# A change to a kernel

A Trainium2 kernel in raw Bass. Each change is traced through the code before it is run; then its result is given, and at the end why.

## The inputs

The reference program's inputs, by name, type and shape:

~~~text
x: float32 [16, 512, 384]
adj: float32 [16, 512, 512]
L0_gnn_Wq: float32 [384, 384]
L0_gnn_bq: float32 [384]
L0_gnn_Wk: float32 [384, 384]
L0_gnn_bk: float32 [384]
L0_gnn_Wv: float32 [384, 384]
L0_gnn_bv: float32 [384]
L0_gnn_beta: float32 []
L1_gnn_Wq: float32 [384, 384]
L1_gnn_Wk: float32 [384, 384]
L1_gnn_Wv: float32 [384, 384]
L1_gnn_bv: float32 [384]
L1_gnn_Wo: float32 [384, 384]
L1_gnn_bo: float32 [384]
~~~

## The kernel

This version passes the check below.

~~~python
from contextlib import ExitStack
import concourse.bass as bass
from concourse import mybir
F32 = mybir.dt.float32
F32R = mybir.dt.float32r
ACT = mybir.ActivationFunctionType
ALU = mybir.AluOpType
AX = mybir.AxisListType
B, N, D, H = 16, 512, 384, 12
HD = D // H
P = 128
NT = N // P
DT = D // P
HC = P // HD
STEPS = DT
QUADS = P // HD
UNITS = HC * NT
RING = 3
TURNS = NT - 1
HALVES = 2
PARTS = 1 + HALVES
GRAPHS = 2 * B
def layer_of(g):
    return g // B
def chunk(s):
    return s // DT, s % DT
def in_step(g, c, t):
    g0, a0 = chunk(DT * g + c - 1)
    g1, a1 = chunk(DT * g + c + 1)
    out = []
    if t == 0:
        out += [("zero", g, c)]
    if t == 1:
        out += [("qk", g1, 2 * a1)]
    if t == 2:
        out += [("qk", g1, 2 * a1 + 1)]
    if t == 3:
        out += [("spread", g0, a0)]
        out += [("tp", g, HC * c + j) for j in range(HC)]
    if layer_of(g) == 0:
        more = {
            (0, 0): [("v", g, 2)],
            (0, 3): [("v", g, 3)],
            (1, 1): [("post", g - 1, 0), ("post", g - 1, 1)],
            (1, 2): [("post", g - 1, 2), ("post", g - 1, 3)],
            (1, 3): [("hT", g + 1, i) for i in range(DT)],
            (2, 0): [("v", g + 1, 0)],
            (2, 3): [("v", g + 1, 1)],
        }
    else:
        more = {
            (0, 1): [("v", g, 2)],
            (0, 3): [("v", g, 3)],
            (1, 1): [("post", g - 1, 0), ("post", g - 1, 1)],
            (1, 2): [("post", g - 1, 2)],
            (1, 3): [("hT", g + 1, i) for i in range(DT)],
            (2, 0): [("post", g - 1, 3)],
            (2, 1): [("v", g + 1, 0)],
            (2, 3): [("v", g + 1, 1)],
        }
    return [x for x in out + more.get((c, t), []) if exists(*x)]
def exists(kind, g, i):
    return 0 <= g < GRAPHS and (layer_of(g) == 1 or kind not in ("zero", "spread"))
def step_before(g, c, t):
    n = (DT * g + c) * NT + t - 1
    return in_step(*chunk(n // NT), n % NT) if n >= 0 else []
def pv_in_step(g, c, t):
    if t == TURNS:
        return None
    s = DT * g + c - (2 if t == 0 else 1)
    return (*chunk(s), (2, 0, 1)[t]) if s >= 0 else None
OPENING = [("hT", 0, i) for i in range(DT)] + [("qk", 0, 0), ("qk", 0, 1), ("v", 0, 0), ("v", 0, 1)]
CLOSING = [("spread", GRAPHS - 1, DT - 1)] + [("post", GRAPHS - 1, i) for i in range(NT)]
def ring_places():
    steps = [x for g in range(GRAPHS) for c in range(STEPS) for t in range(NT) for x in in_step(g, c, t)]
    slot, replaces, held = {}, {}, [None] * RING
    for n, x in enumerate(OPENING + steps + CLOSING):
        slot[x], replaces[x] = n % RING, held[n % RING]
        held[n % RING] = x
    return slot, replaces
ROUNDINGS = {(B - 1, 1, 0): 2, (B - 1, 1, 2): 0, (B - 1, 2, 1): 1}
SPLITS = {(B - 1, 1, 1): 2, (B - 1, 1, 3): 0, (B - 1, 2, 1): 1}
def two_layers(nc, x, adj, weights, bq, bk, bv, bo, beta, x1, out, mem):
    scale = float(HD) ** -0.5, float(D) ** -0.5
    q_scale, s_scale = (-scale[0], scale[1] / 2), (1.0, -2.0)
    masked = 2.0 ** 56
    slot, replaces = ring_places()
    m = mem
    per_graph = {"qk": 2 * DT, "hT": DT, "v": NT, "post": NT, "zero": DT, "spread": DT, "tp": HC * DT}
    x_in, x_out = (x, x1), (x1, out)
    with ExitStack() as ctx:
        def sem(name):
            return ctx.enter_context(nc.semaphore(name))
        raw_in = [[sem(f"raw_in_{n}_{layer}") for n in "qkv"] for layer in range(2)]
        small_in, bv_in, bo_in, wo_in = sem("small_in"), [sem("bv_in_0"), sem("bv_in_1")], sem("bo_in"), sem("wo_in")
        weights_high, weights_split = [sem(f"high_{n}") for n in "qkv"], [sem(f"split_{n}") for n in "qkv"]
        x_first, x_loaded, res_loaded, x_stored = sem("x_first"), sem("x_loaded"), sem("res_loaded"), sem("x_stored")
        adj_loaded = [sem("adj_loaded_0"), sem("adj_loaded_1")]
        moved = [[[sem(f"moved_{c}_{half}_{layer}") for half in range(HALVES)] for c in range(DT)] for layer in range(2)]
        pv_ready, pv_done = sem("pv_ready"), sem("pv_done")
        const_set, ident_cleared, small_done = sem("const_set"), sem("ident_cleared"), sem("small_done")
        scores_ready, scores_done, exp_done, turned = sem("scores_ready"), sem("scores_done"), sem("exp_done"), sem("turned")
        ready = {k: sem(f"{k}_ready") for k in per_graph}
        done = {k: sem(f"{k}_done") for k in per_graph}
        recip_dve, recip_done, keep_step, ksum_done = sem("recip_dve"), sem("recip_done"), sem("keep_step"), sem("ksum_done")
        v_added, biassum_done, part_done = sem("v_added"), sem("biassum_done"), sem("part_done")
        stats_done, mv_done, rstd_step, h_done = sem("stats_done"), sem("mv_done"), sem("rstd_step"), sem("h_done")
        hT_high, mask_done, bias_done = sem("hT_high"), sem("mask_done"), sem("bias_done")
        res_added, bo_added = sem("res_added"), sem("bo_added")
        block = ctx.enter_context(nc.Block())
        LOADS, MOVES = 16, 16 * QUADS * QUADS // HALVES
        def nth(kind, g, i):
            return per_graph[kind] * (g - B if kind in ("zero", "spread") else g) + i + 1
        def tokens(dram):
            return dram.rearrange("(t p) n -> p t n", p=P)
        def steps():
            return [(g, c, t) for g in range(GRAPHS) for c in range(STEPS) for t in range(NT)]
        @block.sync
        def _(sp):
            def load_weight(layer, n):
                sp.dma_start(m.raw[layer][n], weights[layer][n].rearrange("(t p) n -> p t n", p=P)).then_inc(raw_in[layer][n], 16)
            def load_row(dst, row, signal):
                sp.dma_start(dst[:], row.rearrange("(a n) -> a n", a=1).to_broadcast([P, D])).then_inc(signal, 16)
            def move(g, c):
                s = DT * g + c
                sp.wait_ge(turned, TURNS * (s + 1))
                for half in range(HALVES):
                    if s:
                        sp.wait_ge(pv_ready, PARTS * (s - 1) + half + 2)
                    for n in range(QUADS):
                        for a in (half, half + HALVES):
                            to = (a - half + n) % QUADS
                            sp.dma_start(m.pk[HD * to:HD * (to + 1), a], m.pt[HD * a:HD * (a + 1), s % 2, to]).then_inc(moved[layer_of(g)][c][half], 16)
            sp.dma_start(m.xin[:], tokens(x[0])).then_inc(x_first, 16)
            sp.dma_start(m.beta[:], beta.rearrange("(a n) -> a n", a=1).to_broadcast([P, 1])).then_inc(small_in, 16)
            sp.dma_start(m.bq[:], bq).then_inc(small_in, 16)
            sp.dma_start(m.bk[:], bk).then_inc(small_in, 16)
            for n in range(3):
                load_weight(0, n)
            load_row(m.bva, bv[0], bv_in[0])
            load_row(m.bvx, bv[1], bv_in[1])
            for g in range(GRAPHS):
                for c in range(STEPS):
                    move(g, c)
                    if (g, c) == (B - 2, 2):
                        load_weight(1, 2)
                    if (g, c) == (B - 1, 0):
                        for n, last in ((0, 2), (1, 0)):
                            sp.wait_ge(weights_split[last], 2)
                            load_weight(1, n)
                        sp.wait_ge(v_added, NT * B)
                        load_row(m.bva, bo, bo_in)
                    if (g, c) == (B, 1):
                        sp.wait_ge(res_added, NT * B)
                        sp.dma_start(m.wo[:], weights[1][3].rearrange("(t p) n -> p t n", p=P)).then_inc(wo_in, 16)
        @block.tensor
        def _(pe):
            halves = [(t, x, y) for t in range(DT) for x, y in ((0, 0), (0, 1), (1, 0))]
            def scores(g, c, t):
                s = DT * g + c
                if t == 0:
                    pe.wait_ge(done["qk"], nth("qk", g, 2 * c + 1))
                if s or t:
                    pe.wait_ge(scores_done, UNITS * s + HC * t)
                for j in range(HC):
                    rows = slice(HD * j, HD * (j + 1))
                    mm = nc.tensor.matmul(m.sc[:, j, :], m.q[rows, s % 2, P * t:P * (t + 1)], m.k[rows, s % 2, :], start=True, stop=True)
                mm.then_inc(scores_ready, 1)
            def item(kind, g, i):
                to = m.ring[:, slot[kind, g, i], :]
                if replaces[kind, g, i]:
                    pe.wait_ge(done[replaces[kind, g, i][0]], nth(*replaces[kind, g, i]))
                if kind == "tp":
                    s, j = DT * g + i // HC, i % HC
                    pe.wait_ge(exp_done, UNITS * s + HC * TURNS + j + 1)
                    for n in range(QUADS):
                        mm = nc.tensor.transpose(to[:, P * n:P * (n + 1)], m.s[:, TURNS % 2, j, P * n:P * (n + 1)], m.ident[:])
                if kind == "hT":
                    pe.wait_ge(h_done, NT * (g + 1))
                    for t in range(NT):
                        mm = nc.tensor.transpose(to[:, P * t:P * (t + 1)], m.xin[:, t, P * i:P * (i + 1)], m.ident[:])
                if kind == "qk":
                    pe.wait_ge(done["hT"], nth("hT", g, DT - 1))
                    if i < 2 and g % B == 0:
                        pe.wait_ge(weights_split[i], layer_of(g) + 1)
                    w, a = (m.wq, m.wk)[i % 2], i // 2
                    for n, (t, x, y) in enumerate(halves):
                        mm = nc.tensor.matmul(to, w[y][:, t, P * a:P * (a + 1)], m.hT[x][:, t, :], start=n == 0, stop=n == 3 * DT - 1)
                if kind == "v":
                    if i == 0:
                        pe.wait_ge(done["hT"], nth("hT", g, DT - 1))
                        if g % B == 0:
                            pe.wait_ge(weights_split[2], layer_of(g) + 1)
                    for n, (t, x, y) in enumerate(halves):
                        mm = nc.tensor.matmul(to[:, 0:D], m.hT[x][:, t, P * i:P * (i + 1)], m.wv[y][:, t, :], start=n == 0, stop=n == 3 * DT - 1)
                if kind == "zero":
                    at = (g + i) % 2
                    pe.wait_ge(ksum_done, nth("zero", g, i))
                    for t in range(NT):
                        mm = nc.tensor.matmul(to[:, HC * t:HC * (t + 1)], m.q[:, at, P * t:P * (t + 1)], m.ksum[:, at, :], start=True, stop=True)
                if kind == "spread":
                    pe.wait_ge(recip_done, nth("spread", g, i))
                    for t in range(NT):
                        mm = nc.tensor.transpose(to[:, P * t:P * (t + 1)], m.rwide[:, t, :], m.ident[:])
                if kind == "post":
                    if i == 0:
                        pe.wait_ge(pv_done, DT * (g + 1))
                        if g == B:
                            pe.wait_ge(wo_in, 16)
                    for t in range(DT):
                        o = m.oT[:, t, P * i:P * (i + 1)]
                        if layer_of(g):
                            mm = nc.tensor.matmul(to[:, 0:D], o, m.wo[:, t, :], start=t == 0, stop=t == DT - 1)
                        else:
                            mm = nc.tensor.transpose(to[:, P * t:P * (t + 1)], o, m.ident[:])
                mm.then_inc(ready[kind], 1)
            def pv(g, c, part):
                s = DT * g + c
                v = m.v[:, g % 2]
                if part == 0:
                    if c == 0:
                        pe.wait_ge(v_added, NT * (g + 1))
                    if s:
                        pe.wait_ge(pv_done, s)
                    pe.wait_ge(done["tp"], nth("tp", g, HC * c + HC - 1))
                else:
                    pe.wait_ge(moved[layer_of(g)][c][part - 1], MOVES * (g % B + 1))
                    quads = slice(part - 1, QUADS, HALVES)
                for n in range(QUADS):
                    for j in range(HC):
                        to = m.out[HD * j:HD * (j + 1), :]
                        if part == 0:
                            to, p = to[:, TURNS * P:N], m.pl[:, j, P * n:P * (n + 1)]
                        else:
                            to = to.rearrange("p (t a e) -> p t a e", a=QUADS, e=HD)[:, 0:TURNS, quads]
                            p = m.pk[:, quads, j].rearrange("p a (i t e) -> p i t a e", i=QUADS, e=HD)[:, n]
                        mm = nc.tensor.matmul(to, v[:, n, P * c + HD * j:P * c + HD * (j + 1)], p, start=n == 0, stop=n == QUADS - 1)
                mm.then_inc(pv_ready, 1)
            pe.wait_ge(const_set, m.consts)
            for x in OPENING:
                item(*x)
            scores(0, 0, 0)
            for g, c, t in steps():
                n = (DT * g + c) * NT + t + 1
                if n < GRAPHS * DT * NT:
                    scores(*chunk(n // NT), n % NT)
                for x in in_step(g, c, t):
                    if x[0] == "qk":
                        item(*x)
                if pv_in_step(g, c, t):
                    pv(*pv_in_step(g, c, t))
                for x in in_step(g, c, t):
                    if x[0] != "qk":
                        item(*x)
            pv(GRAPHS - 1, DT - 2, HALVES)
            pv(GRAPHS - 1, DT - 1, 0)
            for x in CLOSING:
                if x[0] == "post" and x[2] == 0:
                    pv(GRAPHS - 1, DT - 1, 1)
                    pv(GRAPHS - 1, DT - 1, 2)
                item(*x)
        @block.vector
        def _(dve):
            def scores(g, c, t):
                layer, b = layer_of(g), g % B
                s = DT * g + c
                at = s % 2
                if t == 0 and s - 2 >= DT * B:
                    dve.wait_ge(recip_done, s - DT * B - 1)
                if c == 0:
                    if layer == 0:
                        dve.wait_ge(bias_done, NT * b + t + 1)
                    elif t == 0:
                        dve.wait_ge(adj_loaded[1], LOADS * (b + 1))
                if s or t > 1:
                    if t == 1:
                        dve.wait_ge(ready["tp"], HC * s)
                    else:
                        dve.wait_ge(turned, TURNS * s + max(t - 1, 0))
                dve.wait_ge(scores_ready, NT * s + t + 1)
                for j in range(HC):
                    nc.vector.tensor_tensor_reduce(out=m.s[:, t % 2, j, :], in0=m.sc[:, j, :], in1=m.bias[g % 2][:, t, :],
                                                   scale=s_scale[layer], scalar=3.0e38, op0=ALU.add, op1=ALU.min,
                                                   accum_out=m.nmax[at][:, t, j:j + 1]).then_inc(scores_done, 1)
            def turn(g, c, t):
                s = DT * g + c
                if t == 0 and s >= 2:
                    g2, a2 = chunk(s - 2)
                    for half in range(HALVES):
                        dve.wait_ge(moved[layer_of(g2)][a2][half], MOVES * (g2 % B + 1))
                dve.wait_ge(exp_done, UNITS * s + HC * (t + 1))
                to = m.pt[:, s % 2].rearrange("p a j (i t e) -> p (j i) a t e", i=NT, e=HD)[:, :, :, t, :]
                nc.vector.transpose(out=to, in_=m.s[:, t % 2].rearrange("p j (i a e) -> p (j i) a e", a=QUADS, e=HD)).then_inc(turned, 1)
            def recip(g, c):
                s = DT * g + c
                dve.wait_ge(exp_done, UNITS * (s + 1))
                nc.vector.reciprocal(m.recip[g % 2][:, :, HC * c:HC * (c + 1)], m.sums[s % 2][:]).then_inc(recip_dve, 1)
            def item(kind, g, i):
                frm = m.ring[:, slot[kind, g, i], :]
                if kind == "hT":
                    dve.wait_ge(hT_high, nth("hT", g, i))
                    nc.vector.scalar_tensor_tensor(out=m.hT[1][:, i, :], in0=frm, scalar=0.0, in1=m.hT[0][:, i, :].bitcast(F32),
                                                   op0=ALU.add, op1=ALU.subtract).then_inc(done["hT"], 1)
                if kind == "zero":
                    b = g - B
                    if i == 0:
                        dve.wait_ge(part_done, 6 * (b + 1))
                        nc.vector.tensor_reduce(m.biassum[:, :, 0], m.eighth[:], AX.X, ALU.add).then_inc(biassum_done, 1)
                        dve.wait_ge(biassum_done, b + 1)
                    dve.wait_ge(ready["zero"], nth("zero", g, i))
                    nc.vector.tensor_tensor(m.rowsum[(g + i) % 2][:], frm[:, 0:UNITS].rearrange("p (t j) -> p t j", t=NT),
                                            m.biassum[:].to_broadcast([P, NT, HC]), ALU.add).then_inc(done["zero"], 1)
                if kind == "post":
                    dve.wait_ge(ready["post"], nth("post", g, i))
                    if layer_of(g):
                        if i == 0:
                            dve.wait_ge(bo_added, g - B + 1)
                        nc.vector.tensor_tensor(m.res[:, i, :], frm[:, 0:D], m.res[:, i, :], ALU.add).then_inc(done["post"], 1)
                    else:
                        if i == 0:
                            dve.wait_ge(recip_dve, DT * (g + 1))
                        if i == 0 and g or i == 3:
                            dve.wait_ge(res_added, NT * g + i // 3)
                        nc.vector.tensor_tensor(m.onorm[:, i % 3, :].rearrange("p (h e) -> p h e", h=H),
                                                frm[:, 0:D].rearrange("p (h e) -> p h e", h=H),
                                                m.recip[g % 2][:, i, :].rearrange("p (h o) -> p h o", o=1).to_broadcast([P, H, HD]),
                                                ALU.mult).then_inc(done["post"], 1)
            def scale_out(g, c):
                if c == 0:
                    dve.wait_ge(ready["post"], nth("post", g - 1, NT - 1))
                dve.wait_ge(done["spread"], nth("spread", g, c))
                dve.wait_ge(pv_ready, PARTS * (DT * g + c + 1))
                nc.vector.tensor_tensor(m.oT[:, c, :], m.out[:], m.rspread[:], ALU.mult).then_inc(pv_done, 1)
            def stats(g, tiles):
                if tiles[0] == 0:
                    if g:
                        dve.wait_ge(x_loaded, LOADS * g)
                    else:
                        dve.wait_ge(x_first, LOADS)
                for t in tiles:
                    nc.vector.bn_stats(m.stats[:, t, :], m.xin[:, t, :]).then_inc(stats_done, 1)
            def aggregate(g):
                if g:
                    dve.wait_ge(h_done, NT * g)
                dve.wait_ge(stats_done, NT * (g + 1))
                for t in range(NT):
                    nc.vector.bn_aggr(m.mv[:, t, :], m.stats[:, t, :]).then_inc(mv_done, 1)
            def split_low(layer, n):
                w = (m.wq, m.wk, m.wv)[n]
                dve.wait_ge(weights_high[n], layer + 1)
                nc.vector.scalar_tensor_tensor(out=w[1][:], in0=m.raw[layer][n], scalar=0.0, in1=w[0][:].bitcast(F32),
                                               op0=ALU.add, op1=ALU.subtract).then_inc(weights_split[n], 1)
            dve.wait_ge(small_in, 48)
            nc.vector.tensor_scalar(m.nbeta[:], m.beta[:], -1.0, None, ALU.mult).then_inc(small_done, 1)
            nc.vector.tensor_scalar(m.bqs[:], m.bq[:], -scale[0], None, ALU.mult).then_inc(small_done, 1)
            stats(0, range(NT))
            aggregate(0)
            for n in range(3):
                split_low(0, n)
            for x in OPENING:
                if x[0] == "hT":
                    item(*x)
            for g, c, t in steps():
                s = DT * g + c
                scores(g, c, t)
                if t == 1 and s >= 2 and layer_of(chunk(s - 2)[0]):
                    scale_out(*chunk(s - 2))
                if t == 0 and s:
                    recip(*chunk(s - 1))
                for x in step_before(g, c, t):
                    item(*x)
                if t:
                    turn(g, c, t - 1)
                if g + 1 < GRAPHS:
                    if (c, t) == (0, 0):
                        stats(g + 1, (0, 1))
                    if (c, t) == (1, 0):
                        stats(g + 1, (2, 3))
                        aggregate(g + 1)
                if (g, c, t) in SPLITS:
                    split_low(1, SPLITS[g, c, t])
            recip(GRAPHS - 1, DT - 1)
            scale_out(GRAPHS - 1, DT - 2)
            scale_out(GRAPHS - 1, DT - 1)
            for x in CLOSING:
                item(*x)
        @block.scalar
        def _(act):
            def exp(g, c, t, j):
                s = DT * g + c
                if t == 0 and j == 0 and s >= 2:
                    act.wait_ge(recip_dve, s - 1)
                act.wait_ge(scores_done, UNITS * s + HC * t + j + 1)
                tile = m.s[:, t % 2, j, :]
                nc.scalar.activation(tile, tile, ACT.Exp, bias=m.nmax[s % 2][:, t, j:j + 1], scale=-1.0,
                                     accum_out=m.sums[s % 2][:, t, j:j + 1]).then_inc(exp_done, 1)
            def relu(g, tiles):
                if tiles[0] == 0:
                    act.wait_ge(rstd_step, 4 * (g + 1))
                for t in tiles:
                    nc.scalar.activation(m.xin[:, t, :], m.xin[:, t, :], ACT.Relu, bias=m.nmr[:, t:t + 1],
                                         scale=m.rstd[:, t:t + 1]).then_inc(h_done, 1)
            def round_weight(layer, n):
                w = (m.wq, m.wk, m.wv)[n]
                act.wait_ge(raw_in[layer][n], 16)
                nc.scalar.activation(w[0][:], m.raw[layer][n], ACT.Copy).then_inc(weights_high[n], 1)
            def item(kind, g, i):
                frm = m.ring[:, slot[kind, g, i], :]
                if kind == "tp":
                    s, j = DT * g + i // HC, i % HC
                    act.wait_ge(ready["tp"], nth("tp", g, i))
                    if j == 0 and s:
                        act.wait_ge(pv_ready, PARTS * (s - 1) + 1)
                    nc.scalar.activation(m.pl[:, j, :], frm, ACT.Copy).then_inc(done["tp"], 1)
                if kind == "hT":
                    act.wait_ge(ready["hT"], nth("hT", g, i))
                    nc.scalar.activation(m.hT[0][:, i, :], frm, ACT.Copy).then_inc(hT_high, 1)
                if kind == "qk":
                    act.wait_ge(ready["qk"], nth("qk", g, i))
                    a = i // 2
                    at = (g + a) % 2
                    to = (m.q, m.k)[i % 2][:, at, :]
                    if layer_of(g) == 0 and i % 2 == 0:
                        nc.scalar.activation(to, frm, ACT.Identity, bias=m.bqs[:, a:a + 1], scale=q_scale[0]).then_inc(done["qk"], 1)
                    elif layer_of(g) == 0:
                        nc.scalar.activation(to, frm, ACT.Identity, bias=m.bk[:, a:a + 1]).then_inc(done["qk"], 1)
                    elif i % 2 == 0:
                        nc.scalar.activation(to, frm, ACT.Copy, scale=q_scale[1]).then_inc(done["qk"], 1)
                    else:
                        if (g - B) * DT + a >= 2:
                            act.wait_ge(ksum_done, (g - B) * DT + a - 1)
                        nc.scalar.activation(to, frm, ACT.Copy, accum_out=m.ksum1[:, at:at + 1]).then_inc(done["qk"], 1)
                if kind == "v":
                    act.wait_ge(ready["v"], nth("v", g, i))
                    nc.scalar.activation(m.v[:, g % 2, i, :], frm[:, 0:D], ACT.Copy).then_inc(done["v"], 1)
                if kind == "spread":
                    act.wait_ge(ready["spread"], nth("spread", g, i))
                    if g == B and i == 0:
                        act.wait_ge(bias_done, NT * B)
                    else:
                        act.wait_ge(pv_done, DT * g + i)
                    nc.scalar.activation(m.rspread[:], frm, ACT.Copy).then_inc(done["spread"], 1)
            soon = ("spread", "tp", "hT")
            def copy_out(g, c):
                act.wait_ge(pv_ready, PARTS * (DT * g + c + 1))
                nc.scalar.activation(m.oT[:, c, :], m.out[:], ACT.Copy).then_inc(pv_done, 1)
            for n in range(3):
                round_weight(0, n)
            relu(0, range(NT))
            act.wait_ge(small_done, 2)
            for x in OPENING:
                item(*x)
            for g, c, t in steps():
                s = DT * g + c
                for j in range(HC):
                    if t == 1 and j == 1 and s >= 2 and layer_of(chunk(s - 2)[0]) == 0:
                        copy_out(*chunk(s - 2))
                    if j == (3, 2, 2, 1)[t]:
                        for x in step_before(g, c, t):
                            if x[0] not in soon:
                                item(*x)
                    exp(g, c, t, j)
                for x in in_step(g, c, t):
                    if x[0] in soon:
                        item(*x)
                if g + 1 < GRAPHS:
                    if (c, t) == (1, 1):
                        relu(g + 1, (0, 1))
                    if (c, t) == (1, 2):
                        relu(g + 1, (2, 3))
                if (g, c, t) in ROUNDINGS:
                    round_weight(1, ROUNDINGS[g, c, t])
            for x in CLOSING:
                item(*x)
        @block.gpsimd
        def _(pool):
            def load_x(g):
                if layer_of(g):
                    pool.wait_ge(x_stored, LOADS * (g - B + 1))
                pool.dma_start(m.xin[:], tokens(x_in[layer_of(g)][g % B])).then_inc(x_loaded, 16)
            def load_adj(g):
                pool.dma_start(m.bias[g % 2][:], tokens(adj[g % B])).then_inc(adj_loaded[layer_of(g)], 16)
            def load_residual(g):
                if g:
                    pool.wait_ge(x_stored, LOADS * g)
                pool.dma_start(m.res[:], tokens(x_in[layer_of(g)][g % B])).then_inc(res_loaded, 16)
            def store(g):
                if layer_of(g):
                    pool.wait_ge(done["post"], nth("post", g, NT - 1))
                else:
                    pool.wait_ge(res_added, NT * (g + 1))
                pool.dma_start(tokens(x_out[layer_of(g)][g % B]), m.res[:]).then_inc(x_stored, 16)
            def rstd(g):
                n = 4 * g
                pool.wait_ge(mv_done, NT * (g + 1))
                if g:
                    pool.wait_ge(h_done, NT * g)
                nc.gpsimd.tensor_tensor(m.veps[:], m.mv[:, :, 1], m.eps[:], ALU.add).then_inc(rstd_step, 1)
                pool.wait_ge(rstd_step, n + 1)
                nc.gpsimd.tensor_tensor(m.rstd[:], m.veps[:], m.neghalf[:], ALU.pow).then_inc(rstd_step, 1)
                pool.wait_ge(rstd_step, n + 2)
                nc.gpsimd.tensor_tensor(m.meanr[:], m.mv[:, :, 0], m.rstd[:], ALU.mult).then_inc(rstd_step, 1)
                pool.wait_ge(rstd_step, n + 3)
                nc.gpsimd.tensor_tensor(m.nmr[:], m.meanr[:], m.negone[:], ALU.mult).then_inc(rstd_step, 1)
            def bias(g, i):
                n = NT * g + i
                tile = m.bias[g % 2][:, i, :]
                if i == 0:
                    pool.wait_ge(adj_loaded[0], LOADS * (g + 1))
                if n:
                    pool.wait_ge(bias_done, n)
                nc.gpsimd.tensor_scalar(m.mask[:], tile, 0.0, masked, ALU.is_le, ALU.mult).then_inc(mask_done, 1)
                pool.wait_ge(mask_done, 2 * n + 1)
                nc.gpsimd.tensor_tensor(tile, tile, m.nbeta[:].to_broadcast([P, N]), ALU.mult).then_inc(mask_done, 1)
                pool.wait_ge(mask_done, 2 * n + 2)
                nc.gpsimd.tensor_tensor(tile, tile, m.mask[:], ALU.add).then_inc(bias_done, 1)
            def add_bv(g, i):
                if g % B == 0 and i == 0:
                    pool.wait_ge(bv_in[layer_of(g)], 16)
                pool.wait_ge(done["v"], nth("v", g, i))
                v = m.v[:, g % 2, i, :]
                nc.gpsimd.tensor_tensor(v, v, (m.bva, m.bvx)[layer_of(g)][:], ALU.add).then_inc(v_added, 1)
            def sum_bias(g):
                b = g - B
                if b:
                    pool.wait_ge(biassum_done, b)
                else:
                    pool.wait_ge(weights_split[1], 2)
                pool.wait_ge(adj_loaded[1], LOADS * (b + 1))
                for half in range(2):
                    tiles = slice(2 * half, 2 * half + 2)
                    n = 6 * b + 3 * half
                    frm = m.bias[g % 2][:, tiles, :]
                    nc.gpsimd.tensor_tensor(m.part[:], frm[:, :, 0:N // 2], frm[:, :, N // 2:N], ALU.add).then_inc(part_done, 1)
                    pool.wait_ge(part_done, n + 1)
                    nc.gpsimd.tensor_tensor(m.part[:, :, 0:N // 4], m.part[:, :, 0:N // 4], m.part[:, :, N // 4:N // 2], ALU.add).then_inc(part_done, 1)
                    pool.wait_ge(part_done, n + 2)
                    nc.gpsimd.tensor_tensor(m.eighth[:, tiles, :], m.part[:, :, 0:N // 8], m.part[:, :, N // 8:N // 4], ALU.add).then_inc(part_done, 1)
                    pool.wait_ge(part_done, n + 3)
            def add_residual(g, i):
                if i == 0:
                    pool.wait_ge(res_loaded, LOADS * (g + 1))
                pool.wait_ge(done["post"], nth("post", g, i))
                nc.gpsimd.tensor_tensor(m.res[:, i, :], m.res[:, i, :], m.onorm[:, i % 3, :], ALU.add).then_inc(res_added, 1)
            def add_bo(g):
                if g == B:
                    pool.wait_ge(bo_in, 16)
                pool.wait_ge(res_loaded, LOADS * (g + 1))
                nc.gpsimd.tensor_tensor(m.res[:], m.res[:], m.bva[:].rearrange("p (a n) -> p a n", a=1).to_broadcast([P, NT, D]),
                                        ALU.add).then_inc(bo_added, 1)
            def sum_k(g, a):
                at = (g + a) % 2
                pool.wait_ge(done["qk"], nth("qk", g, 2 * a + 1))
                nc.gpsimd.tensor_scalar(m.ksum[:, at, :], m.headmask[:], m.ksum1[:, at:at + 1], None, ALU.mult).then_inc(ksum_done, 1)
            def keep(g, c):
                s = DT * g + c
                n = s - DT * B
                pool.wait_ge(done["zero"], n + 1)
                pool.wait_ge(recip_dve, s + 1)
                if n:
                    pool.wait_ge(recip_done, n)
                nc.gpsimd.tensor_scalar(m.mz[:], m.nmax[s % 2][:], 0.0, None, ALU.is_equal).then_inc(keep_step, 1)
                nc.gpsimd.tensor_scalar(m.rz[:], m.rowsum[s % 2][:], 0.0, None, ALU.is_equal).then_inc(keep_step, 1)
                pool.wait_ge(keep_step, 4 * n + 2)
                nc.gpsimd.tensor_tensor(m.mz[:], m.mz[:], m.rz[:], ALU.mult).then_inc(keep_step, 1)
                pool.wait_ge(keep_step, 4 * n + 3)
                nc.gpsimd.tensor_scalar(m.mz[:], m.mz[:], -1.0, 1.0, ALU.mult, ALU.add).then_inc(keep_step, 1)
                pool.wait_ge(keep_step, 4 * n + 4)
                if n:
                    pool.wait_ge(ready["spread"], n)
                def wide(ap):
                    return ap.rearrange("p t (j o) -> p t j o", o=1).to_broadcast([P, NT, HC, HD])
                nc.gpsimd.tensor_tensor(m.rwide[:].rearrange("p t (j e) -> p t j e", e=HD), wide(m.recip[g % 2][:, :, HC * c:HC * (c + 1)]),
                                        wide(m.mz[:]), ALU.mult).then_inc(recip_done, 1)
            v_adds = ({(0, 0): (0, 1), (0, 1): (0, 2), (1, 0): (0, 3), (2, 1): (1, 0)},
                      {(0, 0): (0, 1), (0, 2): (0, 2), (1, 0): (0, 3), (2, 2): (1, 0)})
            load_adj(0)
            nc.gpsimd.memset(m.neghalf[:], -0.5).then_inc(const_set, 1)
            nc.gpsimd.memset(m.negone[:], -1.0).then_inc(const_set, 1)
            nc.gpsimd.memset(m.eps[:], 1e-5).then_inc(const_set, 1)
            nc.gpsimd.memset(m.ident[:], 0.0).then_inc(ident_cleared, 1)
            nc.gpsimd.memset(m.headmask[:], 1.0).then_inc(ident_cleared, 1)
            pool.wait_ge(ident_cleared, 2)
            nc.gpsimd.affine_select(out=m.ident[:], in_=m.ident[:], compare_op=ALU.not_equal, fill=1.0, base=0,
                                    pattern=[[-1, P]], channel_multiplier=1).then_inc(const_set, 1)
            nc.gpsimd.affine_select(out=m.headmask[:], in_=m.headmask[:], compare_op=ALU.is_ge, fill=0.0, base=0,
                                    pattern=[[-HD, HC]], channel_multiplier=1).then_inc(ident_cleared, 1)
            pool.wait_ge(ident_cleared, 3)
            nc.gpsimd.affine_select(out=m.headmask[:], in_=m.headmask[:], compare_op=ALU.is_ge, fill=0.0, base=HD - 1,
                                    pattern=[[HD, HC]], channel_multiplier=-1).then_inc(const_set, 1)
            pool.wait_ge(const_set, m.consts)
            rstd(0)
            pool.wait_ge(small_done, 2)
            bias(0, 0)
            pool.wait_ge(ready["hT"], DT)
            load_x(1)
            bias(0, 1)
            bias(0, 2)
            add_bv(0, 0)
            bias(0, 3)
            load_residual(0)
            for g, c, t in steps():
                s = DT * g + c
                layer = layer_of(g)
                if t == 1 and s - 1 >= DT * B:
                    keep(*chunk(s - 1))
                if t == 3 and DT * B <= s + 1 < DT * GRAPHS:
                    sum_k(*chunk(s + 1))
                if (c, t) in v_adds[layer] and g + v_adds[layer][c, t][0] < GRAPHS:
                    d, i = v_adds[layer][c, t]
                    add_bv(g + d, i)
                if g + 1 < GRAPHS:
                    if layer == 0 and (c, t) == (0, 0):
                        pool.wait_ge(bias_done, NT * (g + 1))
                        if g:
                            pool.wait_ge(scores_done, UNITS * DT * g)
                        load_adj(g + 1)
                    if layer and (c, t) == (1, 0):
                        pool.wait_ge(scores_done, UNITS * DT * g + UNITS)
                        load_adj(g + 1)
                    if (c, t) == (1, 0):
                        rstd(g + 1)
                    if layer_of(g + 1) == 0 and (c, t) in ((0, 3), (1, 1), (1, 2)):
                        bias(g + 1, {(0, 3): 0, (1, 1): 1, (1, 2): 2}[c, t])
                    if layer_of(g + 1) and (c, t) == (2, 2):
                        sum_bias(g + 1)
                    if g + 2 < GRAPHS and (c, t) == (2, 0):
                        pool.wait_ge(ready["hT"], nth("hT", g + 1, DT - 1))
                        load_x(g + 2)
                if g:
                    if g > 1 and (c, t) == (0, 1):
                        load_residual(g - 1)
                    if layer_of(g - 1) and (c, t) == (0, 3):
                        add_bo(g - 1)
                    if layer_of(g - 1) == 0:
                        for i in {(1, 3): (0, 1), (2, 1) if layer else (2, 0): (2, 3)}.get((c, t), ()):
                            add_residual(g - 1, i)
                    if (c, t) == ((2, 2) if layer else (2, 1)):
                        store(g - 1)
                if g + 1 < GRAPHS and layer_of(g + 1) == 0 and (c, t) == (1, 3):
                    bias(g + 1, TURNS)
            load_residual(GRAPHS - 1)
            add_bo(GRAPHS - 1)
            keep(GRAPHS - 1, DT - 1)
            store(GRAPHS - 1)
            pool.wait_ge(x_stored, LOADS * GRAPHS)
class Memory:
    def __init__(self, nc, ctx):
        def sb(name, shape, dt=F32):
            return ctx.enter_context(nc.sbuf_tensor(name, shape, dt))
        def ps(name, shape):
            return ctx.enter_context(nc.psum_tensor(name, shape, F32))
        self.consts = 5
        self.wq, self.wk, self.wv = ([sb(f"{n}{i}", [P, DT, D], F32R) for i in range(2)] for n in ("wq", "wk", "wv"))
        self.wo = sb("wo", [P, DT, D])
        self.bq, self.bqs, self.bk = sb("bq", [P, DT]), sb("bqs", [P, DT]), sb("bk", [P, DT])
        self.bva, self.bvx = sb("bva", [P, D]), sb("bvx", [P, D])
        self.beta, self.nbeta = sb("beta", [P, 1]), sb("nbeta", [P, 1])
        self.ident, self.headmask = sb("ident", [P, P]), sb("headmask", [P, HC])
        self.neghalf, self.negone, self.eps = (sb(n, [P, NT]) for n in ("neghalf", "negone", "eps"))
        self.xin, self.res = sb("xin", [P, NT, D]), sb("res", [P, NT, D])
        self.stats, self.mv = sb("stats", [P, NT, 6]), sb("mv", [P, NT, 2])
        self.veps, self.rstd, self.meanr, self.nmr = (sb(n, [P, NT]) for n in ("veps", "rstd", "meanr", "nmr"))
        self.hT = [sb(f"hT{i}", [P, DT, N], F32R) for i in range(2)]
        self.q, self.k = sb("q", [P, 2, N]), sb("k", [P, 2, N])
        self.v = sb("v", [P, 2, NT, D])
        self.bias = [sb(f"bias{i}", [P, NT, N]) for i in range(2)]
        self.biassum, room = sb("biassum", [P, NT, 1]), sb("room", [P, 2 * N + NT * N // 8])
        self.part = room[:, 0:N].rearrange("p (h n) -> p h n", h=2)
        self.rwide = room[:, N:2 * N].rearrange("p (t n) -> p t n", t=NT)
        self.eighth = room[:, 2 * N:2 * N + NT * N // 8].rearrange("p (t n) -> p t n", t=NT)
        self.mask = sb("mask", [P, N])
        self.rspread = self.mask
        self.s = sb("s", [P, 2, HC, N])
        self.pt = sb("pt", [P, 2, QUADS, HC, QUADS * TURNS * HD])
        self.raw = ([self.pt[:, 0, i].rearrange("p a (b n) -> p (a b) n", b=1)[:, 0:DT, :] for i in range(3)],
                    [room[:, 0:DT * D].rearrange("p (t n) -> p t n", t=DT)] * 3)
        self.pk, self.pl = sb("pk", [P, QUADS, HC, QUADS * TURNS * HD]), sb("pl", [P, HC, N])
        self.nmax = [sb(f"nmax{i}", [P, NT, HC]) for i in range(2)]
        self.rowsum = [sb(f"rowsum{i}", [P, NT, HC]) for i in range(2)]
        self.sums = [sb(f"sums{i}", [P, NT, HC]) for i in range(2)]
        self.mz, self.rz = sb("mz", [P, NT, HC]), sb("rz", [P, NT, HC])
        self.recip = [sb(f"recip{i}", [P, NT, H]) for i in range(2)]
        self.ksum1, self.ksum = sb("ksum1", [P, 2]), sb("ksum", [P, 2, HC])
        self.oT = sb("oT", [P, DT, N])
        self.onorm = self.wo
        self.sc = ps("sc", [P, HC, N])
        self.out = ps("out", [P, N])
        self.ring = ps("ring", [P, RING, N])
def two_attention_layers(nc: bass.Bass, x, adj, wq0, bq0, wk0, bk0, wv0, bv0, beta0, wq1, wk1, wv1, bv1, wo1, bo1, out):
    x1 = nc.dram_tensor("x_between", [B, N, D], F32, kind="Internal").ap()
    with ExitStack() as ctx:
        mem = Memory(nc, ctx)
        two_layers(nc, x, adj, ((wq0, wk0, wv0), (wq1, wk1, wv1, wo1)), bq0, bk0, (bv0, bv1), bo1, beta0, x1, out, mem)
def kernel(x, adj, L0_gnn_Wq, L0_gnn_bq, L0_gnn_Wk, L0_gnn_bk, L0_gnn_Wv, L0_gnn_bv, L0_gnn_beta,
           L1_gnn_Wq, L1_gnn_Wk, L1_gnn_Wv, L1_gnn_bv, L1_gnn_Wo, L1_gnn_bo):
    import numpy as _np
    import concourse.bacc as _bacc
    from concourse import mybir as _mybir
    from concourse.bass_utils import run_bass_kernel_spmd as _run
    def columns(a):
        return _np.asarray(a).reshape(-1, 128).T
    ins = {
        "x": x, "adj": adj,
        "wq0": L0_gnn_Wq, "bq0": columns(L0_gnn_bq), "wk0": L0_gnn_Wk, "bk0": columns(L0_gnn_bk),
        "wv0": L0_gnn_Wv, "bv0": L0_gnn_bv, "beta0": _np.asarray(L0_gnn_beta).reshape(1),
        "wq1": _np.asarray(L1_gnn_Wq).T, "wk1": _np.asarray(L1_gnn_Wk).T, "wv1": _np.asarray(L1_gnn_Wv).T,
        "bv1": L1_gnn_bv, "wo1": _np.asarray(L1_gnn_Wo).T, "bo1": L1_gnn_bo,
    }
    nc = _bacc.Bacc("TRN2", target_bir_lowering=False, num_devices=1)
    arrays, args = {}, []
    for name, a in ins.items():
        a = _np.ascontiguousarray(a)
        arrays[f"in_{name}"] = a
        args.append(nc.dram_tensor(f"in_{name}", a.shape, _mybir.dt.from_np(a.dtype), kind="ExternalInput").ap())
    out = nc.dram_tensor("out_x", (16, 512, 384), _mybir.dt.float32, kind="ExternalOutput").ap()
    two_attention_layers(nc, *args, out)
    r = _run(nc, [arrays], core_ids=[0])
    return r.results[0]["out_x"]
~~~

## The check

Each version is built for the chip and then run in the instruction-level simulator with its race detector on. The run must end, and the outputs must be finite and agree with the reference within bounds. A version can fail by a data race, a semaphore race, a deadlock, NaN or inf, wrong values, a read of memory that it has not written, or a refusal by the build. The simulator fills memory that was never written with NaN and refuses most reads of bytes that still belong to an earlier tile.

## Change 1, to the kernel above

~~~diff
--- before.py
+++ after.py
@@ -106,7 +106,7 @@
         v_added, biassum_done, part_done = sem("v_added"), sem("biassum_done"), sem("part_done")
         stats_done, mv_done, rstd_step, h_done = sem("stats_done"), sem("mv_done"), sem("rstd_step"), sem("h_done")
         hT_high, mask_done, bias_done = sem("hT_high"), sem("mask_done"), sem("bias_done")
-        res_added, bo_added = sem("res_added"), sem("bo_added")
+        scaled, res_added, bo_added = sem("scaled"), sem("res_added"), sem("bo_added")
         block = ctx.enter_context(nc.Block())
         LOADS, MOVES = 16, 16 * QUADS * QUADS // HALVES
         def nth(kind, g, i):
@@ -293,6 +293,8 @@
                 nc.vector.transpose(out=to, in_=m.s[:, t % 2].rearrange("p j (i a e) -> p (j i) a e", a=QUADS, e=HD)).then_inc(turned, 1)
             def recip(g, c):
                 s = DT * g + c
+                if c == 0 and g >= 2 and layer_of(g - 2) == 0:
+                    dve.wait_ge(scaled, NT * (g - 1))
                 dve.wait_ge(exp_done, UNITS * (s + 1))
                 nc.vector.reciprocal(m.recip[g % 2][:, :, HC * c:HC * (c + 1)], m.sums[s % 2][:]).then_inc(recip_dve, 1)
             def item(kind, g, i):
@@ -312,19 +314,9 @@
                                             m.biassum[:].to_broadcast([P, NT, HC]), ALU.add).then_inc(done["zero"], 1)
                 if kind == "post":
                     dve.wait_ge(ready["post"], nth("post", g, i))
-                    if layer_of(g):
-                        if i == 0:
-                            dve.wait_ge(bo_added, g - B + 1)
-                        nc.vector.tensor_tensor(m.res[:, i, :], frm[:, 0:D], m.res[:, i, :], ALU.add).then_inc(done["post"], 1)
-                    else:
-                        if i == 0:
-                            dve.wait_ge(recip_dve, DT * (g + 1))
-                        if i == 0 and g or i == 3:
-                            dve.wait_ge(res_added, NT * g + i // 3)
-                        nc.vector.tensor_tensor(m.onorm[:, i % 3, :].rearrange("p (h e) -> p h e", h=H),
-                                                frm[:, 0:D].rearrange("p (h e) -> p h e", h=H),
-                                                m.recip[g % 2][:, i, :].rearrange("p (h o) -> p h o", o=1).to_broadcast([P, H, HD]),
-                                                ALU.mult).then_inc(done["post"], 1)
+                    if i == 0:
+                        dve.wait_ge(bo_added, g - B + 1)
+                    nc.vector.tensor_tensor(m.res[:, i, :], frm[:, 0:D], m.res[:, i, :], ALU.add).then_inc(done["post"], 1)
             def scale_out(g, c):
                 if c == 0:
                     dve.wait_ge(ready["post"], nth("post", g - 1, NT - 1))
@@ -368,7 +360,8 @@
                 if t == 0 and s:
                     recip(*chunk(s - 1))
                 for x in step_before(g, c, t):
-                    item(*x)
+                    if x[0] != "post" or layer_of(x[1]):
+                        item(*x)
                 if t:
                     turn(g, c, t - 1)
                 if g + 1 < GRAPHS:
@@ -430,6 +423,11 @@
                         if (g - B) * DT + a >= 2:
                             act.wait_ge(ksum_done, (g - B) * DT + a - 1)
                         nc.scalar.activation(to, frm, ACT.Copy, accum_out=m.ksum1[:, at:at + 1]).then_inc(done["qk"], 1)
+                if kind == "post" and layer_of(g) == 0:
+                    act.wait_ge(ready["post"], nth("post", g, i))
+                    if i == 0 and g or i == 3:
+                        act.wait_ge(res_added, NT * g + i // 3)
+                    nc.scalar.activation(m.onorm[:, i % 3, :], frm[:, 0:D], ACT.Copy).then_inc(done["post"], 1)
                 if kind == "v":
                     act.wait_ge(ready["v"], nth("v", g, i))
                     nc.scalar.activation(m.v[:, g % 2, i, :], frm[:, 0:D], ACT.Copy).then_inc(done["v"], 1)
@@ -540,7 +538,12 @@
             def add_residual(g, i):
                 if i == 0:
                     pool.wait_ge(res_loaded, LOADS * (g + 1))
+                    pool.wait_ge(recip_dve, DT * (g + 1))
                 pool.wait_ge(done["post"], nth("post", g, i))
+                o = m.onorm[:, i % 3, :].rearrange("p (h e) -> p h e", h=H)
+                nc.gpsimd.tensor_tensor(o, o, m.recip[g % 2][:, i, :].rearrange("p (h o) -> p h o", o=1).to_broadcast([P, H, HD]),
+                                        ALU.mult).then_inc(scaled, 1)
+                pool.wait_ge(scaled, NT * g + i + 1)
                 nc.gpsimd.tensor_tensor(m.res[:, i, :], m.res[:, i, :], m.onorm[:, i % 3, :], ALU.add).then_inc(res_added, 1)
             def add_bo(g):
                 if g == B:
~~~

### Trace

1. Hunks.
- H1: new semaphore `scaled`.
- H2: DVE `recip` waits `scaled >= NT*(g-1)` at c==0 for g in 2..17; guards `m.recip[g%2]`.
- H3: DVE `post` keeps only the layer-1 add. Gone: the layer-0 multiply with its waits on `recip_dve` and `res_added`.
- H4: the DVE loop skips layer-0 `post` items.
- H5: ACT copies ring slot `frm[:, 0:D]` into `m.onorm[:, i%3, :]` and increments `done["post"]`.
- H6: Pool `add_residual` waits `recip_dve`, multiplies `onorm` in place by `recip`, increments and waits `scaled`, then adds.

2. Where each engine handles post(g-1, i), in graph G = g. PE issues posts 0,1 in step (1,1), and 2,3 in (1,2) when G is layer 0. At G = 16: post 2 in (1,2), post 3 in (2,0). ACT takes items not in `soon` from `step_before` when `j == (3,2,2,1)[t]`: posts 0,1 at step (1,2) before exp j=2, posts 2,3 at (1,3) before exp j=1. At G=16, post 3 comes at (2,1), j=2. Pool runs `add_residual` 0,1 at (1,3) and 2,3 at (2,0), or (2,1) at G=16. The CLOSING posts are g=31, layer 1: ACT does nothing, and DVE takes the add.

3. Legality. ACT reads PSUM and writes fp32 SBUF `wo`. Pool reads `onorm` and `recip`, both SBUF. The broadcast has step 0 in the last dim, with partitions from dim 0 only. No new memory. One more semaphore.

4. `done["post"]` now has two incrementers. ACT gives counts 1..64 (g=0..15), DVE 65..128. Can they interleave? DVE's first is post(16,0), after `bo_added >= 1`. `add_bo(16)` sits on Pool at G=17 (0,3), after `add_residual(15,3)` at G=16 (2,1), which waited `done["post"] >= 64`. The handover is ordered.

5. `onorm` WAR. Post i=3 reuses slot 0 and waits `res_added >= 4g+1`, which is add(g,0). Post 0 with g>0 waits `res_added >= 4g`, all adds of g-1. For g=1 that is 4; for g=15, 60 and 61. Posts 1,2 follow post 0 on the ACT queue, behind the same wait. Each add follows its multiply through `pool.wait_ge(scaled, NT*g+i+1)`: 1 for (0,0), 64 for (15,3). The `wo` load waits `res_added >= 64`, which covers the last use of `onorm`.

6. `recip` RAW: Pool waits `recip_dve >= 3(g+1)`; recip(g,2) is number 3g+3. WAR: recip(g,0) overwrites the buffer read by the multiplies of g-2, ending at `scaled = 4(g-1)`, exactly H2's value: 4 for g=2, 64 for g=17. recip(g,1) and recip(g,2) follow on the DVE queue. Those multiplies end at graph g-1 (2,0)/(2,1), and the wait sits at graph g (1,0), so it lies behind. For g=18 the earlier readers are `keep`, untouched.

7. Deadlock: ACT's wait for post 3 now depends on Pool. Take G=1. ACT at (1,3), before exp j=1, waits `res_added >= 1`. Pool reaches add(0,0) in its (1,3) step. Pool's earlier waits:
- `add_bv(1,3)` at (1,0) needs done v, copied by ACT at (1,0).
- `rstd(2)` needs `mv_done >= 12` from DVE (1,0) and `h_done >= 8`, past.
- `bias(2,1)`, `bias(2,2)` are Pool-only; `bias(2,3)` comes after the adds.
- add(0,0) needs `res_loaded >= 16`, `recip_dve >= 3` (DVE at G (0,0)) and `done["post"] >= 1` (ACT (1,2)).
None needs ACT beyond (1,2). At G=15, `sum_bias(16)` is at (2,2), later. At G=16, Pool's (1,3) starts with `sum_k(16,2)`, needing done qk(16,5). PE issues that in (1,2); ACT copies it at (1,3), j=1, first in list order. `keep(16,0)` at (1,1) needs `recip_dve >= 49`, from DVE (1,0), behind `scaled >= 60`, met in graph 15. ACT's wait for 61 is at (2,1), later than all these.

8. Ring replacement cycles between PE and ACT. Layer-0 list order from (1,1): qk4, p0, p1 | qk5, p2, p3 | tp×4, hT×3. Each replaces the item three back. PE issues qk first, so issue order within these steps equals list order.
- qk5 replaces qk4; p2 replaces p0; p3 replaces p1. ACT finishes all three at (1,2), j=2, needing only `scores_done` for j 0,1 of (1,2) and PE's (1,1) items.
- tp4 replaces qk5, tp5 p2, tp6 p3, tp7 tp4. PE's (1,3): scores(2,0) needs done qk5; tp waits `exp_done` of (1,3). ACT does qk5, p2, p3 before exps j=1..3, and these need PE's (1,2) items only. Scores (1,3) is issued at the head of PE's (1,2).
- PE's p0 waits `pv_done >= 3(g+1)`, from ACT `copy_out` at (1,1), j=1, earlier on ACT.
At G=16: (1,3) holds spread, tp×4, hT×3 after qk5, p2. spread replaces p1, tp4 qk5, tp5 p2: all done before ACT's tp copies. (2,0) holds zero, p3, then qk(17,0), v. PE's qk(17,1) at (2,2) is three after p3... counting zero, p3, qk(17,0), v(17,0), qk(17,1): qk(17,1) replaces p3, done by ACT at (2,1). No cycle forms.

9. PSUM. Each ring slot is 512 fp32, one bank. ACT reads after `ready["post"]`; PE rewrites after `done["post"]`. DVE no longer reads the post item in that slot in layer 0, so that item has no second reader in the bank.

10. Implicit orderings lost with the removed DVE waits. DVE waited `ready["post"]` in layer 0. Did anything lean on it? `oT` is read by PE posts of g-1 and rewritten by ACT `copy_out(G,0)`, s+2, at G (2,1). That waits `pv_ready` for pv(G,0,2), issued by PE at (2,0). At G=16, `copy_out` does not apply to (16,0): `scale_out` has its own `ready["post"]` wait, value 64. In layer 0, ACT itself now waits `ready["post"]` for post 3 at (1,3), before (2,1). The removed `res_added` waits on DVE: DVE's layer-1 write of `res` is behind `bo_added`, which follows `res_loaded` and `x_stored`. The removed `recip_dve` self-wait guarded only the removed read. `sums` WAR has its own wait in `exp`.

11. Neighbours. On Pool, the multiply for i+1 touches slot (i+1)%3 while add i reads slot i%3; disjoint. Multiply 3 on slot 0 waits `done["post"]`, behind ACT's wait on add 0. On ACT, the copy sits between in-place exps on `m.s` and touches neither `s` nor `sums`. Only Pool increments `scaled`, and only Pool increments `res_added`.

12. Values. `onorm` = fp32 copy of the transposed output, times `recip[g%2][:, i, h]` per head, added to `res`. Same product as before, in fp32. `recip` is fully written by the three `recip` calls before the read.

13. Forecast. Counts match for first, middle and boundary graphs, and no cycle appeared. The riskiest new access is Pool's read of `m.recip[g%2]` against DVE's later overwrite, closed by `dve.wait_ge(scaled, NT * (g - 1))`. Next is ACT's rewrite of `onorm` slot 0, closed by the `res_added` wait. A pass is expected; a missed cycle around graph 16 is the residual risk.

Verdict before the run: it passes the check (chance of passing: 82 in 100).

### Result

The version passed the check. It also gave the right result on a Trainium2 chip.

## Why change 1 passed

A near version failed with a data race:

~~~text
RaceCondition: Single-core race (core 0)
WRITE(recip0) without proper synchronization with prior op READ(recip0) which is Pool instruction #81, but this WRITE is only synchronized with Pool instructions through #79.
Prior Instruction I-26391 :  PL TensorTensor wait:S[post_done]>=3 out=[dt.float32@wo_set+768:[[1152, 128], [1, 384]]] in=[dt.float32@wo_set+768:[[1152, 128], [1, 384]], dt.float32@recip0_set+24:[[48, 128], [1, 12], [0, 32]]] op=AluOpType.mult  update:S[scaled]++1
Current Instruction I-16674 : DVE Reciprocal wait:S[exp_done]>=112 out=[dt.float32@recip0_set:[[48, 128], [12, 4], [1, 4]]] in=[dt.float32@sums0_set:[[16, 128], [1, 16]]]  update:S[recip_dve]++1
~~~

From that version to this one:

~~~diff
--- before.py
+++ after.py
@@ -294,4 +294,6 @@
             def recip(g, c):
                 s = DT * g + c
+                if c == 0 and g >= 2 and layer_of(g - 2) == 0:
+                    dve.wait_ge(scaled, NT * (g - 1))
                 dve.wait_ge(exp_done, UNITS * (s + 1))
                 nc.vector.reciprocal(m.recip[g % 2][:, :, HC * c:HC * (c + 1)], m.sums[s % 2][:]).then_inc(recip_dve, 1)
~~~

The change moves the read of `m.recip[g % 2]` from VectorE to GpSimd. VectorE still overwrites that buffer two graphs later, so the pair now needs a semaphore between engines. The Trainium skill, "Trainium Architecture — The Big Picture", states that the engines synchronize only through semaphores.

The message names this pair.
- **Read:** `post_done>=3`, `wo_set+768` (slot 2 × 384) and `recip0_set+24` (2 × 12) identify the multiply in `add_residual(0, 2)`.
- **Write:** `exp_done>=112` is 16 × 7, so s = 6 and the write is `recip(2, 0)`.

Without the wait, VectorE was ordered with Pool only through #79. That is likely the last add of `bias(2, 3)`, reached by `bias_done >= 12`, which Pool issues before multiplies 2 and 3.

`dve.wait_ge(scaled, NT * (g - 1))` closes the gap. It asks for 4 at g = 2 and 64 at g = 17, which is every multiply of graph g − 2.

In the original kernel the multiply ran on VectorE and itself raised `done["post"]`. TensorE waits on that before it reuses the ring slot, ahead of the scores behind the later `exp_done` wait. `done["post"]` now marks, in layer 0, only ScalarE's copy.

The chip run of this version was right. The near version on a chip: not run.

The trace in hindsight. Step 6 decided it. It matched H2's value to the last multiply of graph g − 2 (4 for g = 2, 64 for g = 17), and step 13 named the same pair as the near version's message.

Step 8 is false twice.
- "needing only `scores_done` for j 0,1 of (1,2) and PE's (1,1) items": post 0 with g > 0 also waits `res_added >= 4g`, met one graph earlier.
- "these need PE's (1,2) items only": post 3 also waits `res_added >= 4g + 1`, which step 7 had followed to Pool's (1,3) step.

No step rested on left-out lines or a guess. The finished run settles the doubt about a cycle around graph 16.

To carry over. When a change moves a read of a rotating buffer to another engine in raw Bass, find the next write to that slot and check that the writer waits, directly or through other engines' waits, on a semaphore raised by the new reader, at a count that covers its last read. A semaphore that used to mark the read may now mark an earlier instruction.
